# A change to a kernel

A Trainium2 kernel in Tile. Each change is traced through the code before it is run; then its result is given, and at the end why.

## The inputs

From the reference program:

~~~python
kernel_name = 'mk_gnn_resnorm_d1_gnn_r16_4ca5b6'
~~~

The reference program's inputs, by name, type and shape:

~~~text
x: float32 [3125, 768]
src: int32 [53125]
dst: int32 [53125]
edge_type_3: int32 [53125]
L0_gnn_W1: float32 [3, 768, 768]
L0_gnn_q1: float32 [768, 4]
L0_gnn_k1: float32 [768, 4]
L0_gnn_b1: float32 [768]
L0_gnn_W2: float32 [3, 768, 768]
L0_gnn_q2: float32 [768, 1]
L0_gnn_k2: float32 [768, 1]
L0_gnn_b2: float32 [768]
~~~

## The kernel

This version passes the check below. Parts that the changes do not touch are left out, as marked.

~~~python
from contextlib import ExitStack
import concourse.bass as bass
import concourse.tile as tile
from concourse import mybir
from concourse._compat import with_exitstack
from concourse.masks import make_identity
F32 = mybir.dt.float32
F32R = mybir.dt.float32r
F16 = mybir.dt.float16
BF = mybir.dt.bfloat16
I32 = mybir.dt.int32
AF = mybir.ActivationFunctionType
ALU = mybir.AluOpType
AX = mybir.AxisListType
ENG = mybir.EngineType
PSUM = bass.MemoryType.PSUM
DRAM = bass.MemoryType.DRAM
P = 128
NEG_SLOPE = 0.2
EPS = 1e-16
LN_EPS = 1e-5
BIG = float(2**100)
NOWHERE = 1 << 13
GRP = 8
def _index(ap):
    return bass.IndirectOffsetOnAxis(ap=ap, axis=0)
SL = 17
CAP = SL * P
# ... lines 29 to 35 stand in the diff
    tc: tile.TileContext,
    x: bass.AP,
    src: bass.AP,
    dst: bass.AP,
    etype: bass.AP,
    layers,
    out: bass.AP,
):
    nc = tc.nc
    N, D = x.shape
    R = layers[0]["W"].shape[0]
    E = src.shape[0]
    NB = (N + P - 1) // P
    NP = NB * P
    DT = D // P
    HALF = D // 2
    l1, l2 = layers
    H1 = l1["H"]
    F1 = D // H1
    EP = 125
    ET = E // EP
    assert EP * ET == E and D % P == 0 and H1 == 4 and l2["H"] == 1 and R == 3
    RW = D + 4
    HW = RW // 2
    CW = F1 + 1
    LL = FRONT + E + BACK
    NK = (NB - 1) * SL + SLF
    V, S, G, T = nc.vector, nc.scalar, nc.gpsimd, nc.tensor
    OOB = float(1 << 20)
    dram = ctx.enter_context(tc.tile_pool(name="fdram", bufs=1, space=DRAM))
    keep = ctx.enter_context(tc.tile_pool(name="keep", bufs=1))
    first_rows = {0: 0, 1: 1, 2: 2}
    ed_d = dram.tile([4, LL], F32, name="ed_d")
    dr_d = dram.tile([1, LL], BF, name="dr_d")
    tab1 = dram.tile([NP * R, RW], F32, name="ftab1")
    tab2 = dram.tile([(N + P) * R, RW], F32, name="ftab2")
    kt1 = dram.tile([NP * R, 4], F32, name="kt1")
    xb_d = dram.tile([NP + P, D], F32, name="xb_d")
    q1_d = dram.tile([NP + P, H1 * R * 3], BF, name="q1_d")
    w2_d = dram.tile([R * DT * P, 2 * D], F32, name="w2_d")
    ident = keep.tile([P, P], F32, name="fident")
    make_identity(nc, ident)
    row = keep.tile([P, P], F32, name="frow")
    G.iota(row, pattern=[[1, P]], base=0, channel_multiplier=0, allow_small_or_imprecise_dtypes=True)
    col = keep.tile([P, 1], F32, name="fcol")
    G.iota(col, pattern=[[0, 1]], base=0, channel_multiplier=1, allow_small_or_imprecise_dtypes=True)
    rel3 = keep.tile([P, R, 3], F32, name="rel3")
    for r in range(R):
        V.memset(rel3[:, r, :], float(r))
    starts = keep.tile([1, 3, 32], I32, name="starts")
    V.memset(starts, 0)
    n_all = keep.tile([P, NB + 1], F32, name="n_all")
    V.memset(n_all, 0.0)
    s_all = keep.tile([P, NB + 1], F32, name="s_all")
    V.memset(s_all, 0.0)
    cols = keep.tile([P, NB + 1], F32, name="cols")
    V.tensor_copy(cols[:, 0:1], col)
    bad = keep.tile([1, 2], F32, name="bad")
    oidx = keep.tile([P, 1], I32, name="oidx")
    flag = keep.tile([1, 1], I32, name="flag")
    ridx = keep.tile([P, NB, SL], I32, name="ridx")
    rfirst = keep.tile([P, len(first_rows), SL], I32, name="rfirst")
    dl = keep.tile([P, NB, SL + 1], F32, name="fdl")
    rel = keep.tile([P, NB, SL], F32, name="rel")
    pall = keep.tile([P, NB, SL, H1], F32, name="pall")
    q2s = keep.tile([P, NB, R, 3], BF, name="q2s")
    wkq2 = keep.tile([P, R * DT, 2], F32, name="wkq2")
    def split3(to, q, work, shape):
        c = work.tile(shape, F32, name="c3", bufs=2)
        V.tensor_copy(to[0], q)
        V.tensor_sub(c, q, to[0])
        V.tensor_copy(to[1], c)
        c2 = work.tile(shape, F32, name="c3", bufs=2)
        V.tensor_sub(c2, c, to[1])
        V.tensor_copy(to[2], c2)
    class Buffers:
        def __init__(self):
            w = [("W", i) for i in range(R * DT)]
            self.waiting = w[:10] + [("x", 0)] + w[10:] + [("x", b) for b in range(1, NB)]
            self.spare = list(range(6))
            self.at = {}
        def __getitem__(self, key):
            t = share[self.at[key]]
            return t if key[0] == "row" else t[:, :D]
# ... lines 120 to 137 left out
    def prepare(work, bank, wide, half):
# ... lines 139 to 154 left out
        def store(to, t):
            G.dma_start(to[FRONT:FRONT + E].rearrange("(p t) -> p t", p=EP), t)
        dB = tile_(F32)
        V.tensor_scalar(dB, di, BIG, None, op0=ALU.mult)
        store(ed_d[1], dB)
        for a, lo_, n in ((front, 0, FRONT), (pad, FRONT + E, BACK)):
            G.dma_start(ed_d[:, lo_:lo_ + n].rearrange("r (p k) -> p r k", p=P), a)
            G.dma_start(dr_d[0, lo_:lo_ + n].rearrange("(p k) -> p k", p=P), padb[:, :n // P])
# ... lines 163 to 165 left out
        V.scalar_tensor_tensor(rx, si, float(R), ti, op0=ALU.mult, op1=ALU.add)
# ... lines 167 to 170 left out
        G.dma_start(win, bass.AP(tensor=c.tensor, offset=c.offset, ap=[[ET, EP], [1, ET + P]]))
# ... lines 172 to 189 left out
        V.tensor_tensor(junk, dB, win[:, P:ET + P], op=ALU.is_equal)
# ... lines 191 to 211 left out
    def split_parts(work, pts, w, name="t"):
        parts = []
        for i, pt in enumerate(pts):
            H, L = (work.tile([P, 2, w if name != "t" else 2 * P], F32R, name=f"{name}{s}{i}",
                              bufs=2 if name == "t" else 1) for s in "HL")
            S.copy(H[:, :, :w], pt[:, :, :w])
# ... lines 218 to 228 left out
    def weights_kq(buf, work, psum, bank, wk, kqs, wH, wL, nodes, more):
# ... lines 230 to 239 left out
        def turn(m):
            raw = [buf["W", 2 * m + c] for c in range(2)]
            pts = transposes(psum, raw)
            for c in range(2):
                i = 2 * m + c
                S.copy(wH[:, i, :D], raw[c])
                (V if i % 3 == 2 else G).tensor_sub(wL[:, i, :D], raw[c], wH[:, i, :D].bitcast(F32))
                buf.free("W", i)
            return split_parts(work, pts, 2 * P)
        def product(m, parts):
# ... lines 250 to 253 left out
            S.copy(sm[:16], pk[:16, :2 * P])
# ... lines 255 to 277 left out
    def nodes_kq(buf, pre, work, psum, bank, wk, kqs, wH, wL, qq, more, edges_ready):
# ... lines 279 to 289 left out
        def product(m, parts):
# ... lines 291 to 294 left out
            S.copy(sm[:48, :w], pk[:48])
            return sm
        def place(m, sm):
# ... lines 298 to 304 left out
            S.copy(g[:, :nb], pb[:, :48 * nb].rearrange("p (c k) -> p c k", c=nb))
# ... lines 306 to 309 left out
            (G if m < NCH - 4 else nc.sync).dma_start(
                kt1[b * P * R:(b + nb) * P * R, :].rearrange("(c p r) h -> p c r h", c=nb, r=R), kk[:, :nb])
            for c in range(nb):
                (G if m < NCH - 4 else V).tensor_add(qq[:, b + c].rearrange("p h r -> p r h"), g4[:, c, 0, :, 1, :],
                                                     g4[:, c, 1, :, 1, :])
        def first(i):
            g, i = divmod(i, 3)
            r, c = divmod(g, 2)
            if i == 0 and c == 0:
                buf.want("row", r)
# ... lines 320 to 328 left out
            o = buf["row", r]
            if c == 0:
                G.memset(o.rearrange("p (h f) -> p h f", h=H1)[:, :, F1:CW], 1.0)
            S.copy(o.rearrange("p (h f) -> p h f", h=H1)[:, 2 * c:2 * c + 2, :F1],
                   po.pop(g)[:, :HALF].rearrange("p (h f) -> p h f", h=2))
            if c == 1:
                nc.scalar.dma_start(tab1[:P * R, :].rearrange("(p r) f -> p r f", r=R)[:, r, :], o)
                buf.free("row", r)
# ... lines 337 to 363 left out
    def base(b):
        return SLF + (b - 1) * SL if b else 0
# ... lines 366 to 369 left out
    ends = {base(b) + slots(b) - 1 for b in range(NB)}
    regs = {}
    def gather_rows(to, tab, b, j):
# ... lines 373 to 375 left out
        return G.indirect_dma_start(out=to, out_offset=None, in_=tab, in_offset=_index(i[:, j:j + 1]),
# ... lines 377 to 397 left out
    def a_load2(work, b):
        s = a_st[b]
        r0 = start(b, regs)
        s["sT"] = work.tile([P, CAP], BF, name="sT", bufs=2)
        nc.sync.dma_start(s["sT"], at(dr_d, 0, 0, [[0, P], [1, CAP]], r0))
# ... lines 403 to 419 left out
    def phase1(pre, work, psum, wH, wL, qq):
# ... lines 421 to 439 left out
        def a_index2(b):
            pT = st[b]["pi"]
            c = SL + 1
            V.tensor_scalar(dl[:, b, :], pT[:, c:2 * c], 1.0 / BIG, n_all[:, b:b + 1], op0=ALU.mult,
                            op1=ALU.subtract)
            inv = work.tile([P, SL], F32, name="inv", bufs=2)
            V.tensor_scalar(inv, dl[:, b, :SL], float(P), OOB, op0=ALU.is_ge, op1=ALU.mult)
# ... lines 447 to 453 left out
        def a_next(b):
            s = st[b]
            pT = s["pi"]
            T.matmul(pT[:, 64:65], ident[0:1, 0:1].to_broadcast([1, P]), dl[0:1, b, slots(b):slots(b) + 1],
# ... lines 458 to 464 left out
            V.tensor_scalar(junk, dl[:, b, :SL], own, 0.0, op0=ALU.is_lt, op1=ALU.add, accum_out=s["cnt"])
        def a_next2(b):
# ... lines 467 to 476 left out
            V.tensor_copy(cols[:, m], low)
# ... lines 478 to 487 left out
        def a_q(b):
            s = st[b]
            V.tensor_scalar(s["sT"], s["sT"], cols[:, b:b + 1], None, op0=ALU.is_equal)
            s["oh"] = work.tile([P, SL, R * 3], F32, name="oh", bufs=2)
            V.tensor_tensor(s["oh"], rel[:, b, :, None].to_broadcast([P, SL, R * 3]),
                            rel3.rearrange("p r s -> p (r s)")[:, None, :].to_broadcast([P, SL, R * 3]),
                            op=ALU.is_equal)
        def a_q2(b):
# ... lines 496 to 499 left out
            for j in range(SL):
                T.matmul(pq[:, j // hs, (j % hs) * nq:(j % hs + 1) * nq], s["sT"][:, j * P:(j + 1) * P],
# ... lines 502 to 529 left out
        def a_scan(b):
# ... lines 531 to 538 left out
            S.activation(s["e"], s["e"], AF.Exp)
# ... lines 540 to 556 left out
        def d_split(b):
            xr, p3 = st.pop(("x", b))
            xT = xt[b].rearrange("p s (c t) n -> p s c (t n)", c=2)
            S.copy(xT[:, 0], p3)
# ... lines 561 to 580 left out
        def d_row(b, r, c):
# ... lines 582 to 586 left out
            S.copy(to, po[:, :HALF].rearrange("p (h f) -> p h f", h=2))
# ... lines 588 to 601 left out
        def w_split(i):
            w = w2.pop(i)
            hl = work.tile([P, 2, D], F32R, name="w2hl", bufs=1)
            S.copy(hl[:, 0, :], w)
# ... lines 606 to 683 left out
    def phase2(work, psum, wH, wL):
# ... lines 685 to 702 left out
        def high(k):
            b, j = slot(k)
            g = gs[k % NG]
            if whole(k):
                sel = work.tile([P, H1, P], F32, name="L", bufs=3)
                for h in range(H1):
                    V.tensor_scalar(sel[:, h], row, dl[:, b, j:j + 1], pall[:, b, j, h:h + 1],
                                    op0=ALU.is_equal, op1=ALU.mult)
                st[k] = sel
                return
            H = work.tile([P, RW], F32R, name="H", bufs=4)
            for h in range(H1):
                c = slice(h * CW, (h + 1) * CW)
                S.activation(H[:, c], g[:, c], AF.Copy, scale=pall[:, b, j, h:h + 1])
            sel = work.tile([P, P], F32R, name="sel", bufs=4)
            (V if k % 3 == 0 else G).tensor_scalar(sel, row, dl[:, b, j:j + 1], None, op0=ALU.is_equal)
            st[k] = [sel, H]
        def low(k):
# ... lines 721 to 725 left out
            L = work.tile([P, RW], F32R, name="L", bufs=3)
# ... lines 727 to 731 left out
        def sums(k):
# ... lines 733 to 736 left out
            if whole(k):
                sel = st.pop(k)
                for h in range(H1):
                    c = slice(h % 2 * CW, (h % 2 + 1) * CW)
                    T.matmul(acc[:, h // 2, c], sel[:, h], gs[k % NG][:, h * CW:(h + 1) * CW], start=False,
                             stop=(k in ends2), skip_group_check=True)
                return
            sel, H, L = st.pop(k)
            for i, a in enumerate((H, L)):
                for c in range(2):
                    T.matmul(acc[:, c, :HW], sel, a[:, c * HW:(c + 1) * HW], start=(j == 0 and i == 0),
# ... lines 748 to 759 left out
        def e_x(b):
            s = blk[b]
            s["ey"] = work.tile([P, D], F32, name="ey", bufs=1)
            S.activation(s["ey"], s["y"], AF.Exp)
# ... lines 764 to 774 left out
        def e_s(b):
# ... lines 776 to 778 left out
            S.copy(hT[:, 0], p3)
# ... lines 780 to 782 left out
            hT = s["hT"].rearrange("p s (c t) n -> p s c (t n)", c=2)
            V.tensor_sub(hT[:, 1], p3, hT[:, 0].bitcast(F32))
        def d_part(b, r, c, i):
            s = blk[b]
            if i == 0:
                s["po", r, c] = psum.tile([P, 512], F32, name="po", bufs=2)
            po, hT = s["po", r, c], s["hT"]
            wd = HW if c == 0 else HALF
            sl = slice(c * HW, c * HW + wd)
            for t in (2 * i, 2 * i + 1):
                for n, (k, w) in enumerate(((0, wH), (0, wL), (1, wH))):
                    T.matmul(po[:, :wd], hT[:, k, t, :], w[:, r * DT + t, sl], start=(t == 0 and n == 0),
                             stop=(t == DT - 1 and n == 2))
        def d_row(b, r, c):
            s = blk[b]
            wd = HW if c == 0 else HALF
            po = s["po", r, c]
            o = s["o"] = rows[(b * R + r) % 3] if c == 0 else s["o"]
            S.copy(o[:, c * HW:c * HW + wd], po[:, :wd])
            if c == 0:
                if r == 0:
                    s["q"] = work.tile([P, R], F32, name="q2", bufs=2)
                V.tensor_copy(s["q"][:, r:r + 1], po[:, HALF + 1:HW])
            else:
                nc.sync.dma_start(nodes(b, tab2.rearrange("(n r) f -> n r f", r=R))[:, r, :], o)
        def d_q(b):
            split3([q2s[:, b, :, i] for i in range(3)], blk[b]["q"], work, [P, R])
        ev = {}
        def when(k, f, *a):
            ev.setdefault(k, []).append((f, a))
        LAG = 8
        first = SLF + LAG - 1
        for d, f in ((0, e_h), (1, e_t), (1, e_s), (1, e_s2)):
            when(first + d, f, order[0])
        for i, b in enumerate(order):
            e = SLF + i * SL + LAG
            if i > 0:
                for d, f in ((0, e_y), (1, e_x), (2, e_h), (3, e_t), (4, e_s), (4, e_s2)):
                    when(e + d, f, b)
            e += 6
            for m in range(6 * R):
                rc = divmod(m // 3, 2)
                k = e + m * SL // (6 * R) if i else first + 2 + m * (SL + 6) // (6 * R)
                when(k, d_part, b, *rc, m % 3)
                if m % 3 == 2:
                    when(k + 1, d_row, b, *rc)
            when(e + 2 + SL, d_q, b)
        for k in range(max(ev) + 1):
            if k < NK:
                gather(k)
            if k in (14, 19, 23, 26, 28):
                next(last_w2, None)
            if 0 <= k - LAG < NK:
                sums(k - LAG)
            if k == first:
                e_y(order[0])
                e_x(order[0])
            if 0 <= k - LAG + 2 < NK:
                low(k - LAG + 2)
            if 0 <= k - LAG + 3 < NK:
                high(k - LAG + 3)
            for f, a in ev.get(k, []):
                f(*a)
            if k == NK + LAG:
                for b in range(len(xbs)):
                    x_load3(b)
    def x_load3(b):
        nc.sync.dma_start(xbs[b % len(xbs)], nodes(b, xb_d))
    def phase3(work, psum):
        for i in range(2):
            xbs.append(work.tile([P, D], F32, name=f"xb3_{i}", bufs=1))
            x_load3(len(xbs) - 1)
        NG = 36
        gs = work.tile([P, NG, RW], F32, name="G", bufs=1)
        als = [work.tile([P, SL + 2], F32, name=f"al2_{i}", bufs=1) for i in range(2)]
        for t in als:
            V.memset(t, 0.0)
        blk = {}
        st = {}
        whole_dep = mybir.DependencyInfo(mybir.DependencyClass.Sync, mybir.DependencyReason.DATA)
# ... lines 863 to 868 stand in the diff
        def a_load(b):
            s = blk[b] = {}
            r0 = start(b, regs)
            s["f"] = work.tile([SL, 3 * P + 1], F32, name="f", bufs=2)
            nc.sync.dma_start(s["f"], at(ed_d, 3, -P - 1, [[P, SL], [1, 3 * P + 1]], r0))
            s["d"] = work.tile([1, CAP], BF, name="d", bufs=2)
            nc.sync.dma_start(s["d"], at(dr_d, 0, 0, [[CAP, 1], [1, CAP]], r0))
        def a_spread(b, i):
            s = blk[b]
# ... lines 878 to 893 stand in the diff
                            op=ALU.is_equal)
        def a_q2(b):
            s = blk[b]
            nq = R * 3
            pq = s["pq"] = psum.tile([P, 512], F32, name="pq", bufs=1)
            for j in range(SL):
                T.matmul(pq[:, j * nq:(j + 1) * nq], s["sT"][:, j * P:(j + 1) * P],
                         q2s[:, b].rearrange("p r s -> p (r s)"), start=True, stop=True)
        def a_q3(b):
            s = blk[b]
            oh = s["oh"]
            V.tensor_mul(oh, oh, s["pq"][:, :SL * R * 3].rearrange("p (j k) -> p j k", j=SL))
            s["qe"] = work.tile([P, SL], F32, name="qe", bufs=2)
            V.tensor_reduce(s["qe"], oh, AX.X, ALU.add)
        def a_alpha(b):
            s = blk[b]
            a = work.tile([P, SL], F32, name="a", bufs=2)
            i = 0
            while i < slots(b):
                c = (base(b) + i) % NG
                n = min(slots(b) - i, NG - c)
                V.tensor_add(a[:, i:i + n], s["qe"][:, i:i + n], gs[:, c:c + n, HALF])
                i += n
            if i < SL:
                V.tensor_copy(a[:, i:], s["qe"][:, i:])
            al = als[b % 2]
            V.scalar_tensor_tensor(al[:, 1:SL + 1], a, NEG_SLOPE, a, op0=ALU.mult, op1=ALU.max)
        def a_turn(b):
            pa = blk[b]["pa"] = psum.tile([P, 512], F32, name="pa", bufs=1)
            for c in range(3):
                T.transpose(pa[:SL, c * P:(c + 1) * P], als[b % 2][:, c:c + SL], ident)
        def a_scan(b):
            s = blk[b]
            pa, f = s["pa"], s["f"]
            F = work.tile([SL, 3 * P], F32, name="F", bufs=1)
            V.tensor_tensor_scan(F, f[:, 0:3 * P], pa[:SL, :3 * P], -3e38, op0=ALU.add, op1=ALU.max)
            B = work.tile([SL, 2 * P], F32, name="B", bufs=1)
            V.tensor_tensor_scan(B[:, ::-1], f[:, P + 1:3 * P + 1][:, ::-1], F[:, P:3 * P][:, ::-1], -3e38,
                                 op0=ALU.add, op1=ALU.max)
            s["e"] = work.tile([SL, P], F32, name="e", bufs=2)
            V.tensor_sub(s["e"], pa[:SL, P:2 * P], B[:, :P])
        def a_exp(b):
            e = blk[b]["e"]
            S.activation(e, e, AF.Exp)
        def a_back(b):
            s = blk[b]
            T.transpose(s["pa"][:, 3 * P:3 * P + SL], s["e"], ident[:SL, :SL])
        def a_put(b):
            s = blk[b]
            s["p"] = work.tile([P, SL], F32, name="p2", bufs=3)
            V.tensor_copy(s["p"], s["pa"][:, 3 * P:3 * P + SL])
            s["np"] = work.tile([P, SL], F32, name="np2", bufs=3)
            V.tensor_scalar(s["np"], s["pa"][:, 3 * P:3 * P + SL], -1.0, None, op0=ALU.mult)
        def whole(k):
            return k % 3 == 0 if late(k) else k * WHOLE[0] % WHOLE[1] < WHOLE[0]
        def late(k):
            return k >= NK - SL
        def high(k):
            b, j = slot(k)
            g = gs[:, k % NG, :]
            p = blk[b]["p"][:, j:j + 1]
            if whole(k):
                sel = work.tile([P, P], F32, name="selp", bufs=4)
                S.activation(sel, row, AF.Abs, bias=dl[:, b, j:j + 1], scale=-1.0)
                S.activation(sel, sel, AF.Relu, bias=p, scale=blk[b]["np"][:, j:j + 1])
                st[k] = [sel, g]
                return
# ... lines 961 to 967 stand in the diff
                return
            b, j = slot(k)
            g = gs[:, k % NG, :]
            L = work.tile([P, RW], F32R, name="L", bufs=3)
            V.scalar_tensor_tensor(L, g, blk[b]["p"][:, j:j + 1], st[k][1].bitcast(F32), op0=ALU.mult, op1=ALU.subtract)
            st[k].append(L)
        def sums(k):
            b, j = slot(k)
            sel, *parts = st.pop(k)
            if j == 0:
                blk[b]["acc"] = psum.tile([P, 2, 512], F32, name="acc", bufs=2)
            acc = blk[b]["acc"]
            for i, a in enumerate(parts):
                for c in range(2):
                    T.matmul(acc[:, c, :HW], sel, a[:, c * HW:(c + 1) * HW], start=(j == 0 and i == 0),
                             stop=(k in ends and i == len(parts) - 1))
        def e_y(b):
            s = blk[b]
            acc = s["acc"]
            rz = work.tile([P, 1], F32, name="rz", bufs=2)
            V.tensor_scalar(rz, acc[:, 1, D + 2 - HW:D + 3 - HW], EPS, None, op0=ALU.add)
            V.reciprocal(rz, rz)
            y = s["y"] = xbs[b % len(xbs)]
            yc = y.rearrange("p (c f) -> p c f", c=2)
            V.scalar_tensor_tensor(yc, acc[:, :, :HALF], rz, yc, op0=ALU.mult, op1=ALU.add)
        def e_n(b):
            s = blk[b]
            y = s["y"]
            stats = work.tile([P, 2, V.BN_STATS_DIM], F32, name="stats", bufs=2)
            for c in range(2):
                V.bn_stats(stats[:, c, :], y[:, c * HALF:(c + 1) * HALF])
            s["mv"] = work.tile([P, V.BN_AGGR_DIM], F32, name="mv", bufs=2)
            V.bn_aggr(s["mv"], stats)
            s["sd"] = work.tile([P, 1], F32, name="sd", bufs=2)
            V.tensor_scalar(s["sd"], s["mv"][:, 1:2], LN_EPS, None, op0=ALU.add)
        def e_sd(b):
            sd = blk[b]["sd"]
            S.activation(sd, sd, AF.Sqrt)
        def e_low(b):
            s = blk[b]
            sd = s["sd"]
            V.reciprocal(sd, sd)
            s["low"] = work.tile([P, 1], F32, name="low", bufs=2)
            V.scalar_tensor_tensor(s["low"], s["mv"][:, 0:1], -1.0, sd, op0=ALU.mult, op1=ALU.mult)
        def e_out(b):
            s = blk[b]
            y = s["y"]
            S.activation(y, y, AF.Identity, bias=s["low"], scale=s["sd"])
            if b == NB - 1:
                i = G.indirect_dma_start(out=out, out_offset=_index(oidx), in_=y, in_offset=None, bounds_check=N - 1,
                                         oob_is_err=False)
            elif b == 0:
                i = nc.sync.dma_start(out[0:P, :], y)
            else:
                n = nc.sync.value_load(starts[0:1, 2, b:b + 1], min_val=0, max_val=N - P)
                i = nc.sync.dma_start(out[bass.ds(n, P), :], y)
            if b > 0:
                tc.add_manual_dep(i.ins, stored[-1].name, whole_dep, reason="the next group's rows go over this one's")
            stored.append(i.ins)
        ev = {}
        def when(k, f, *a):
            ev.setdefault(k, []).append((f, a))
# ... lines 1030 to 1040 stand in the diff
            if b + len(xbs) < NB:
                when(e + LAG + 20, x_load3, b + len(xbs))
            for d, f in ((1, e_y), (2, e_n), (5, e_sd), (6, e_low), (8, e_out)):
                when(e + LAG + d, f, b)
        for k in range(max(ev) + 1):
            if k < NK:
                gather(k)
            if 0 <= k - LAG < NK:
                sums(k - LAG)
            for f, a in ev.get(k, []):
                f(*a)
            if 0 <= k - LAG + 2 < NK:
                low(k - LAG + 2)
            if 0 <= k - LAG + 3 < NK:
                high(k - LAG + 3)
    with tc.manual_schedule():
        with tc.tile_pool(name="share", bufs=1) as pool:
            share = [pool.tile([P, RW], F32, name=f"share{i}") for i in range(9)]
            two = pall.rearrange("p b j h -> p (b j h)")
            xbs = [t[:, :D] for t in share] + [two[:, i * D:(i + 1) * D] for i in range(2)]
            with tc.tile_pool(name="wbuf", bufs=1) as wbuf:
                wH = wbuf.tile([P, R * DT, D + 2], F32R, name="wH")
                wL = wbuf.tile([P, R * DT, D + 2], F32R, name="wL")
                with tc.tile_pool(name="pre", bufs=1) as pre:
                    qq = pre.tile([P, NB, H1, R], F32, name="qq")
                    with tc.tile_pool(name="work0", bufs=1) as work, tc.tile_pool(
                        name="psum0", bufs=1, space=PSUM
                    ) as psum:
                        bank = psum.tile([P, 512], F32, name="bank")
                        bits = prepare(work, bank, share[8], share[6].bitcast(BF))
                        def more(n):
                            for _ in range(n):
                                next(bits, None)
                        buf = Buffers()
                        more(1)
                        wk, kqs = (work.tile([P, DT, P], F32R, name=n) for n in ("wk", "kqs"))
                        def edges_ready():
                            more(100)
                            a_load(pre, 0)
                        turns = nodes_kq(buf, pre, work, psum, bank, wk, kqs, wH, wL, qq, more, edges_ready)
                        weights_kq(buf, work, psum, bank, wk, kqs, wH, wL, next(turns), more)
                        next(turns)
                    with tc.tile_pool(name="work1", bufs=1) as work, tc.tile_pool(
                        name="psum1", bufs=1, space=PSUM
                    ) as psum:
                        phase1(pre, work, psum, wH, wL, qq)
                with tc.tile_pool(name="work2", bufs=1) as work, tc.tile_pool(name="psum2", bufs=1, space=PSUM) as psum:
                    phase2(work, psum, wH, wL)
            with tc.tile_pool(name="work3", bufs=1) as work, tc.tile_pool(name="psum3", bufs=1, space=PSUM) as psum:
                phase3(work, psum)
    return nc.values_load(flag, min_val=0, max_val=1 << 24)
@with_exitstack
def kernel_body(
    ctx: ExitStack,
    tc: tile.TileContext,
    x: bass.AP,
    src: bass.AP,
    dst: bass.AP,
    etype: bass.AP,
    layers,
    out: bass.AP,
):
    nc = tc.nc
    N, D = x.shape
    R = layers[0]["W"].shape[0]
    E = src.shape[0]
    NB = (N + P - 1) // P
    NP = NB * P
    DT = D // P
    HALF = D // 2
    EP = 125
    ET = E // EP
    assert EP * ET == E and D % P == 0
    NS = (E + NB * P) // P + 1
    NSP = (NS + GRP - 1) // GRP * GRP
    GG, GJ = 17, 25
    assert GG * GJ == ET
    dram = ctx.enter_context(tc.tile_pool(name="dram", bufs=1, space=DRAM))
    const = ctx.enter_context(tc.tile_pool(name="const", bufs=1))
    wpool = ctx.enter_context(tc.tile_pool(name="wpool", bufs=1))
# ... lines 1121 to 1124 left out
    row = const.tile([P, P], F32, name="row")
    nc.gpsimd.iota(row, pattern=[[1, P]], base=0, channel_multiplier=0,
                   allow_small_or_imprecise_dtypes=True)
    col = const.tile([P, 1], F32, name="col")
    nc.gpsimd.iota(col, pattern=[[0, 1]], base=0, channel_multiplier=1,
                   allow_small_or_imprecise_dtypes=True)
    rec = const.tile([P, NS, 4], I32, name="rec")
    dl = const.tile([P, NS], F32, name="dl")
# ... lines 1133 to 1149 left out
    def attention_weights(ly, w, kq, work, psum):
        H = ly["H"]
        for r in range(R):
            for t in range(DT):
                wT = work.tile([P, DT, P], F32, name="wT")
                for g in range(2):
# ... lines 1156 to 1158 left out
                    nc.scalar.copy(wT[:, 3 * g:3 * g + 3, :].rearrange("p a b -> p (a b)"), pt[:, :3 * P])
# ... lines 1160 to 1163 left out
                nc.scalar.copy(w[:, t, r, :, HALF:HALF + H], pk[:, :2 * H].rearrange("p (s h) -> p s h", s=2))
    def table_rows(ly, work):
        H = ly["H"]
        F = D // H
        rows = [work.tile([P, D + 2 * H], F32, name=f"row{i}", bufs=1) for i in range(3)]
# ... lines 1169 to 1171 left out
    def dense(ly, block, w, rows, tab, qtab, work, psum, before=None):
# ... lines 1173 to 1179 left out
        for b in range(NB):
# ... lines 1181 to 1185 left out
            for g in range(2):
# ... lines 1187 to 1189 left out
                nc.scalar.copy(xT[:, 3 * g:3 * g + 3, :].rearrange("p a b -> p (a b)"), pt[:, :3 * P])
            qt = work.tile([P, R, 4], F32, name="qt", bufs=2)
            for r in range(R):
                o = rows[n_rows % 3]
                n_rows += 1
                for c in range(2):
# ... lines 1196 to 1205 left out
                    nc.scalar.copy(to, feats)
                    if c == 0:
                        nc.scalar.copy(o[:, RW - H:RW], po[:, HALF:CW])
                    else:
                        got = po[:, HALF:CW]
                        nc.scalar.copy(qt[:, r, :], got if H == 4 else got.to_broadcast([P, 4]))
                nc.sync.dma_start(tab[r * NP + b * P:r * NP + (b + 1) * P, :], o)
            nc.sync.dma_start(qtab.rearrange("(r n) h -> n r h", r=R)[b * P:(b + 1) * P], qt)
    def count_edges(prep):
# ... lines 1215 to 1232 left out
        nc.vector.tensor_tensor(oh, blk[:, None, :].to_broadcast([EP, NB, ET]),
                                row[:EP, :NB, None].to_broadcast([EP, NB, ET]), op=ALU.is_equal)
# ... lines 1235 to 1245 left out
        nc.vector.tensor_scalar(below, row[:EP, :EP], col[:EP], None, op0=ALU.is_gt)
# ... lines 1247 to 1249 left out
    def place_edges(prep, psum, erec, oh, s, cnt, below, ones):
# ... lines 1251 to 1262 left out
        base = prep.tile([EP, NB], F32, name="base")
        nc.vector.tensor_scalar(base, start[:EP, :NB], float(P), -1.0, op0=ALU.mult, op1=ALU.add)
        nc.vector.tensor_add(base, base, pc[:EP, 1, :NB])
        nc.vector.tensor_add(s, s, base[:, :, None].to_broadcast([EP, NB, ET]))
# ... lines 1267 to 1278 left out
        for t in range(ET):
            i = nc.gpsimd.indirect_dma_start(out=rec_d, out_offset=_index(to[:, t:t + 1]),
                                             in_=erec[:, t, :], in_offset=None)
            tc.declare_no_dep(i.ins, group="records", reason="no two edges share a row")
# ... lines 1283 to 1285 left out
        nc.gpsimd.iota(ks, pattern=[[1, NS]], base=0, channel_multiplier=0,
# ... lines 1287 to 1294 left out
        for b in range(NB):
            at, end = start[:, b:b + 1], start[:, b + 1:b + 2]
            nc.vector.scalar_tensor_tensor(sb, ks, at, sb, op0=ALU.is_ge, op1=ALU.add)
            nc.vector.scalar_tensor_tensor(first, ks, at, first, op0=ALU.is_equal, op1=ALU.add)
            nc.vector.scalar_tensor_tensor(last, ks1, end, last, op0=ALU.is_equal, op1=ALU.add)
        nc.vector.tensor_scalar(first, first, -4.0 * BIG, None, op0=ALU.mult)
        nc.vector.tensor_scalar(last, last, -float(NOWHERE), float(NOWHERE), op0=ALU.mult, op1=ALU.add)
        nc.vector.scalar_tensor_tensor(last, sb, float(P), last, op0=ALU.mult, op1=ALU.add)
        nc.vector.tensor_scalar(dest, last, col, None, op0=ALU.add)
        return scattered
    def read_slots(prep, psum, scattered):
# ... lines 1306 to 1309 left out
        nc.vector.tensor_copy(dl, rec[:, :, 2])
        for k0 in range(0, NSP, P):
# ... lines 1312 to 1314 left out
            nc.tensor.transpose(pd[:m, :], dl[:, k0:k0 + m], ident)
# ... lines 1316 to 1320 left out
    def edges(ly, tab, qtab, agg, work, psum):
# ... lines 1322 to 1340 left out
        def scores(k):
# ... lines 1342 to 1345 left out
            sT = work.tile([P, P], F32, name="sT", bufs=6)
            nc.vector.tensor_scalar(sT, s["drow"], col, None, op0=ALU.is_equal)
            pen = work.tile([P, P], BF, name="pen", bufs=4)
            nc.vector.tensor_scalar(pen, s["drow"], col, -BIG, op0=ALU.not_equal, op1=ALU.mult)
            sel = work.tile([P, P], F32, name="sel", bufs=7)
            nc.vector.tensor_scalar(sel, row, dl[:, k:k + 1], None, op0=ALU.is_equal)
            s.update(al=al, sT=sT, pen=pen, sel=sel)
# ... lines 1353 to 1374 left out
        def by_edge(k):
            s = st[k]
            pm = psum.tile([P, H], F32, name="pm", bufs=2)
            nc.tensor.matmul(pm, s["sT"], s["m"], start=True, stop=True)
            s.update(pm=pm)
        def weights(k):
# ... lines 1381 to 1386 left out
            for h in range(H):
                nc.scalar.activation(sw[:, h, :], s["sel"], AF.Copy, scale=p[:, h:h + 1])
# ... lines 1389 to 1460 left out
    with tc.tile_pool(name="prep", bufs=1) as prep, tc.tile_pool(name="dwork", bufs=2) as work, tc.tile_pool(
# ... lines 1462 to 1554 left out
~~~

## The check

Each version is built for the chip and then run in the instruction-level simulator with its race detector on. The run must end, and the outputs must be finite and agree with the reference within bounds. A version can fail by a data race, a semaphore race, a deadlock, NaN or inf, wrong values, a read of memory that it has not written, or a refusal by the build. The simulator fills memory that was never written with NaN and refuses most reads of bytes that still belong to an earlier tile. Tile gives a tile its slot at its first write; tiles of one tag take their slots in the order in which the code first writes them, while other ready work may be reordered; a deadlock over slots is found when the kernel is built.

## Change 1, to the kernel above

~~~diff
--- before.py
+++ after.py
@@ -29,7 +29,7 @@
 SLF = 14
 FRONT = 256
 BACK = CAP + P + 256
-WHOLE = (17, 25)
+WHOLE = (19, 25)
 @with_exitstack
 def kernel_body(
     ctx: ExitStack,
@@ -863,6 +863,8 @@
         stored = []
         one = work.tile([1, P], BF, name="one", bufs=1)
         V.memset(one, 1.0)
+        cols_p = psum.tile([P, 512], F32, name="cols_p", bufs=1)[:, :P]
+        V.tensor_copy(cols_p, row)
         def gather(k):
             b, j = slot(k)
             gather_rows(gs[:, k % NG, :], tab2, b, j)
@@ -878,16 +880,15 @@
             if i == 0:
                 s["sT"] = work.tile([P, CAP], BF, name="sT", bufs=1)
             n = min(4, SL - 4 * i) * P
-            bc = psum.tile([P, 512], F32, name="bc", bufs=2)
+            bc = psum.tile([P, 512], F32, name="bc", bufs=1)
             T.matmul(bc[:, :n], one, s["d"][:, 4 * i * P:4 * i * P + n], start=True, stop=True)
             s["bc", i] = bc, n
         def a_spread2(b, i):
             s = blk[b]
             bc, n = s["bc", i]
-            S.copy(s["sT"][:, 4 * i * P:4 * i * P + n], bc[:, :n])
+            V.tensor_scalar(s["sT"][:, 4 * i * P:4 * i * P + n], bc[:, :n], cols[:, b:b + 1], None, op0=ALU.is_equal)
         def a_q(b):
             s = blk[b]
-            V.tensor_scalar(s["sT"], s["sT"], cols[:, b:b + 1], None, op0=ALU.is_equal)
             s["oh"] = work.tile([P, SL, R * 3], F32, name="oh", bufs=2)
             V.tensor_tensor(s["oh"], rel[:, b, :, None].to_broadcast([P, SL, R * 3]),
                             rel3.rearrange("p r s -> p (r s)")[:, None, :].to_broadcast([P, SL, R * 3]),
@@ -961,7 +962,10 @@
             H = work.tile([P, RW], F32R, name="H", bufs=4)
             S.activation(H, g, AF.Copy, scale=p)
             sel = work.tile([P, P], F32R, name="sel", bufs=4)
-            (G if late(k) else V).tensor_scalar(sel, row, dl[:, b, j:j + 1], None, op0=ALU.is_equal)
+            if late(k):
+                G.tensor_scalar(sel, row, dl[:, b, j:j + 1], None, op0=ALU.is_equal)
+            else:
+                V.tensor_scalar(sel, cols_p, dl[:, b, j:j + 1], None, op0=ALU.is_equal)
             st[k] = [sel, H]
         def low(k):
             if whole(k):
@@ -1030,11 +1034,12 @@
         LAG = SL + 11
         for b in range(NB):
             when(max(base(b) - 12, 0), a_load, b)
+            q = base(b) - 4 if b > 1 else 2 + 12 * b
             for i in range(5):
-                when(max(base(b) - 4, 2) + 2 * i, a_spread, b, i)
-                when(max(base(b) - 4, 2) + 1 + 2 * i, a_spread2, b, i)
+                when(q + 2 * i, a_spread, b, i)
+                when(q + 1 + 2 * i, a_spread2, b, i)
             for d, f in ((10, a_q), (11, a_q2), (12, a_q3)):
-                when(max(base(b) - 4, 2) + d, f, b)
+                when(q + d, f, b)
             e = base(b) + slots(b)
             for d, f in ((2, a_alpha), (3, a_turn), (4, a_scan), (5, a_exp), (6, a_back), (7, a_put)):
                 when(e + d, f, b)
~~~

### Trace

1. Hunks in order.
 - `WHOLE = (19, 25)`: selects which slots take the F32 path in phase3. Tags `selp`, `sel`, `H`, `L`.
 - New PSUM tile `cols_p`, bufs=1, sliced to `[:, :P]`, filled by `V.tensor_copy(cols_p, row)`.
 - `bc` goes from bufs=2 to bufs=1.
 - `a_spread2` changes from an ACT copy to a DVE `is_equal` straight out of `bc`. The in-place compare in `a_q` goes.
 - `high` reads `cols_p` instead of `row` on the non-late DVE branch. The late branch stays on G with `row`.
 - Event times: `q = base(b) - 4 if b > 1 else 2 + 12 * b`. Touches the order of spreads, `a_q`, `a_q2`, `a_q3`.

2. PSUM banks of phase3. Is there room? One bank holds 512 fp32. `pq` 1, `pa` 1, `acc` [P,2,512] x 2 = 4, `bc` was 2. That made 8. Now `bc` 1 and `cols_p` 1: 1+1+4+1+1 = 8. The eight banks per partition are exactly filled. phase3 runs after the psum2 pool has closed, so no other PSUM pool is open beside it. SBUF receives no new tile.

3. `cols_p` content. `row` is [P,P] F32, written by the iota in `keep` at the start. The copy writes `[:, :P]`, 128 columns, as 4-byte elements, so the Trainium skill's PSUM write rule (4-byte dtypes for VectorE) is met. The only reader is `V.tensor_scalar(sel, cols_p, dl[:, b, j:j + 1], ...)`, which reads those same 128 columns. The copy stands in the phase3 setup, before any `high`. Columns 128 to 511 are never read. The GpSimd branch `if late(k)` still reads `row` in SBUF, so no GpSimd instruction touches PSUM.

4. Legality of that DVE read: one tensor input in PSUM, one pointer scalar in SBUF, output F32R in SBUF. At most one tensor input comes from PSUM. Values are the same 0..127 integers as `row`, exact in fp32. Its bank is used by DVE alone: the copy writes it, `high` reads it, and no matmul or ACT instruction names it. No bank collision can arise there.

5. `a_spread2`. Input `bc[:, :n]` is fp32 PSUM, `cols[:, b:b + 1]` is SBUF F32, output is BF in SBUF. i = 0..3 gives n = 512, i = 4 gives min(4, 17-16)*128 = 128. Written columns: 0..2047, then 2048..2175, which is CAP = 17*128 = 2176. `a_q2` reads `j * P:(j + 1) * P` for j to 16, ending at 2176. All bytes are written as 0/1 before the read. Is the value changed? Before: BF `d` times 1.0, copied to BF, compared with `cols`. The product of a BF value with 1.0 over K=1 is that BF value, so the BF rounding did nothing. Comparing the fp32 gives the same result.

6. Does anything else need the raw spread in `sT`? `a_q` now makes only `oh` from `rel` and `rel3`; `a_q2` wants the compared `sT`. In the printed phase3, `s["sT"]` is read only there. The compare is not applied twice, since the line in `a_q` is gone.

7. One `bc` slot: can two be live? b=0: q = 2, matmuls at k = 2,4,6,8,10, reads at 3,5,7,9,11. b=1: q = 14, matmuls at 14,16,18,20,22, reads at 15..23. b=2: base = 14+17 = 31, q = 27, reads end at 36. b=3: base 48, q = 44. Each matmul follows the read of the previous `bc`. With the old time for b=1 (10), `a_spread(1,0)` would have met `a_spread(0,4)` at k=10, both live; the new time 14 removes exactly that. Within one k the events belong to one block of spreads only.

8. One `sT` slot: b=0 is last read by `a_q2` at 2+11 = 13. The b=1 tile is first written at 15. b=1's `a_q2` is at 25, and b=2's first write at 28. b=2's `a_q2` is at 38, b=3's first write at 45. The reader is always issued before the next writer, and Tile supplies the wait on its completion.

9. Delay of block 1. `a_q` at 24, `a_q2` at 25, `a_q3` at 26; `a_alpha(1)` at base 14 + 17 + 2 = 33. `qe` exists by then. `pq` (bufs=1): b=0 written at 13, read at 14; b=1 written at 25. `oh` (bufs=2): 12, 24, 37, with reads finished two steps after each. `d` (bufs=2): block 2 loads at 31-12 = 19, reusing block 0's slot, last read at 10. Block 3 loads at 36, and block 1's `d` is last read at `a_spread(1,4)`, k = 22. `f`: unchanged events; block 2's load at 19 follows `a_scan(0)` at 18.

10. Could DVE and PE wait on each other in a ring? In an iteration the order is gather, `sums(k-28)`, events, `low(k-26)`, `high(k-25)`. DVE at `a_spread2` waits for a matmul issued one iteration earlier. That matmul sits behind `sums(k-1-28)`, whose `low` was issued two iterations and `high` three iterations before it. Every wait points to earlier code, and each slot release (steps 7 to 9) also lies earlier, so no cycle closes.

11. `WHOLE`. Outside `late(k)`, `whole(k)` is k*19 % 25 < 19. k=0: 0, whole. k=1: 19, not whole. k=2: 13, whole. k=14 (j=0 of b=1): 266 % 25 = 16, whole. k=31: 589 % 25 = 14, whole. `start=(j == 0 and i == 0)` uses i=0 of whichever part list exists, for each c, and `stop=(k in ends and i == len(parts) - 1)` does the same. So both kinds open and close the group correctly. `low` and `high` ask the same function, hence consistent lists.

12. Slots under the denser pattern. After `sums(j)` at k = j+28, `high(j+3)` is written; live indices j+1..j+3 are three, and `selp`, `sel` and `H` have 4. `L` lives from `low` at j+26 to `sums` at j+28, two live against 3. `gs[:, k % 36]` is read by `sums` at k+28, rewritten by the gather at k+36. `p2` and `np2`: `a_put(b)` for b≥1 at base+24, first `high` at base+25; the last `high` at base+41, the b+3 write at base+75.

13. Values of the extra whole slots: Relu(p - p*|dl - row|) is p at the match and 0 at distance 1 or more, since p - p is exactly 0. The F32 product replaces the H/L split; no loss is expected.

14. Is `WHOLE` used in phase2? The definition of its `whole` is left out. If it is, its matmuls use `start=False`. With (17, 25), k=0 gives 0 and k=14 gives 238 % 25 = 13, both whole at j=0, so the passing version already met that case there, and 19 introduces no new kind. Its tag `L` (bufs=3) is shared: after `sums(k-8)` the live ones are at most k-7, k-6 and k-5, three for any pattern.

15. Weighing. No fault was reached. The riskiest access is the DVE read of the single-buffered `bc` across the block 0/1 boundary; `q = base(b) - 4 if b > 1 else 2 + 12 * b` closes it, with block 0 finished at 11 and 13 before 14. The full eight banks are the next risk and add up. What remains open is the omitted phase2 definition. The forecast is a pass.

Verdict before the run: it passes the check (chance of passing: 88 in 100).

### Result

The version passed the check.

## Why change 1 passed

A near version deadlocked:

~~~text
DeadlockException: Deadlock detected!
Tile f_21364 (needed by I-21365, InstDMACopy from kernel.py::875) is waiting for a slot of tag 'f' (without tag= or offset=, a tile's tag is its name) of pool 'work3' (bufs=2); all of that tag's slots are held by f_21229, f_21242.
Tile bc_21295 (needed by I-21296, InstMatmult from kernel.py::884) is waiting for a slot of tag 'bc' (without tag= or offset=, a tile's tag is its name) of pool 'psum3' (bufs=1); all of that tag's slots are held by bc_21283.
[cut]
~~~

From that version to this one:

~~~diff
--- before.py
+++ after.py
@@ -1035,9 +1035,10 @@
         for b in range(NB):
             when(max(base(b) - 12, 0), a_load, b)
+            q = base(b) - 4 if b > 1 else 2 + 12 * b
             for i in range(5):
-                when(max(base(b) - 4, 2) + 2 * i, a_spread, b, i)
-                when(max(base(b) - 4, 2) + 1 + 2 * i, a_spread2, b, i)
+                when(q + 2 * i, a_spread, b, i)
+                when(q + 1 + 2 * i, a_spread2, b, i)
             for d, f in ((10, a_q), (11, a_q2), (12, a_q3)):
-                when(max(base(b) - 4, 2) + d, f, b)
+                when(q + d, f, b)
             e = base(b) + slots(b)
             for d, f in ((2, a_alpha), (3, a_turn), (4, a_scan), (5, a_exp), (6, a_back), (7, a_put)):
~~~

The riskiest place is the hand-over from block 0 to block 1, with one `bc` slot, one `sT` slot and the reader of `bc` now on V. With `q = base(b) - 4 if b > 1 else 2 + 12 * b`, block 0's last `a_spread2` is at 11 and its `a_q2` at 13. Block 1 spreads from 14 and first writes `sT` at 15.

The near version started block 1 at 10. Its `a_spread2(1, 0)`, at 11, needs the `sT` slot that block 0 keeps until the T matmuls of `a_q2` at 13. Ahead of those on T stands `a_spread(1, 1)`, at 12, which needs the only `bc` slot; that slot is freed by `a_spread2(1, 0)`. This closes a cycle. The message shows `bc_21295` waiting on `bc_21283`; which blocks these are is likely (1, 1) and (1, 0), as the message is cut and names no `sT`. The waiting `f` tile is likely a consequence: `a_load` of block 2, at 19, needs `a_scan(0)`, at 18.

Before the change the same early times stood, but `bc` had two slots, so T could pass `a_spread(1, 1)` and reach `a_q2`. The check's rules say that a tile takes its slot at its first write, and the message shows a tile waiting while another holds the slot. That the slot is freed only after its last reader is how Tile releases a tile: the release depends on all of the tile's accessors.

On a chip. No chip run of this version is shown, and a pass in the simulator leaves that open.

The trace in hindsight. The forecast was right. Steps 7 and 8 decide it: block 0 ends at 11 and 13, before 14 and 15. Step 7 is false in "removes exactly that". The `bc` overlap at 10 alone closes no cycle, since V's read of (0, 4) waits only for an earlier matmul; the new time also removes the `sT` overlap, first write at 11 against last read at 13, which makes the near version's cycle. Step 10 tests the new order soundly but never forms that cycle. Step 14 rests on phase2's left-out `whole`; the simulator pass settles that doubt for the check, and the bank total of eight in step 2 as well.

To carry over. When a tag drops to one slot and its reader moves to another engine, trace the overlap of consecutive blocks through every single-slot tag that reader touches, and look for a cycle across the two tags and both engines' program order.
